# DLRM tower in raw Bass: transpose packs spread over four PSUM banks, second layer in plain fp32, and reordered loads, gathers and lookup moves

A Trainium2 kernel in raw Bass, reviewed for correctness before it was run.

## The reference

~~~python
import numpy as np
import jax
import jax.numpy as jnp
def _softmax(x, axis=-1):
    return jax.nn.softmax(x, axis=axis)
def _gelu(x):
    return jax.nn.gelu(x, approximate=True)
def _silu(x):
    return jax.nn.silu(x)
def _sigmoid(x):
    return jax.nn.sigmoid(x)
def _layernorm(x, axis=-1, eps=1e-05):
    m = jnp.mean(x, axis=axis, keepdims=True)
    v = jnp.var(x, axis=axis, keepdims=True)
    return (x - m) / jnp.sqrt(v + eps)
def _scatter_add(tgt, idx, src, axis=0):
    return tgt.at[idx].add(src)
def _segment_sum(src, seg, n):
    return jax.ops.segment_sum(src, seg, n)
kernel_name = 'mk_dlrm_tower_d1_rec_r8_a98112'
def setup_inputs(seed: int=0):
    np.random.seed(seed)
    _w = jnp.asarray
    def _rec_inputs():
        import jax
        import jax.numpy as jnp
        _tk = jax.random.key(seed)
        ids = jnp.stack([jax.random.randint(jax.random.fold_in(_tk, 200 + f), (2048,), 0, v, jnp.int32) for f, v in enumerate([1000, 1000, 1000, 1000, 1250, 1250, 125000, 1000, 1000, 1000, 1250, 12500, 1000, 1000, 1250, 12500, 1250, 1000, 1250, 1000, 1250, 12500, 1250, 1000, 1000, 12500])], axis=1)
        tbl_0 = 0.05 * jax.random.normal(jax.random.fold_in(_tk, 500 + 0), (1000, 128), jnp.float32)
        tbl_1 = 0.05 * jax.random.normal(jax.random.fold_in(_tk, 500 + 1), (1000, 128), jnp.float32)
        tbl_2 = 0.05 * jax.random.normal(jax.random.fold_in(_tk, 500 + 2), (1000, 128), jnp.float32)
        tbl_3 = 0.05 * jax.random.normal(jax.random.fold_in(_tk, 500 + 3), (1000, 128), jnp.float32)
        tbl_4 = 0.05 * jax.random.normal(jax.random.fold_in(_tk, 500 + 4), (1250, 128), jnp.float32)
        tbl_5 = 0.05 * jax.random.normal(jax.random.fold_in(_tk, 500 + 5), (1250, 128), jnp.float32)
        tbl_6 = 0.05 * jax.random.normal(jax.random.fold_in(_tk, 500 + 6), (125000, 128), jnp.float32)
        tbl_7 = 0.05 * jax.random.normal(jax.random.fold_in(_tk, 500 + 7), (1000, 128), jnp.float32)
        tbl_8 = 0.05 * jax.random.normal(jax.random.fold_in(_tk, 500 + 8), (1000, 128), jnp.float32)
        tbl_9 = 0.05 * jax.random.normal(jax.random.fold_in(_tk, 500 + 9), (1000, 128), jnp.float32)
        tbl_10 = 0.05 * jax.random.normal(jax.random.fold_in(_tk, 500 + 10), (1250, 128), jnp.float32)
        tbl_11 = 0.05 * jax.random.normal(jax.random.fold_in(_tk, 500 + 11), (12500, 128), jnp.float32)
        tbl_12 = 0.05 * jax.random.normal(jax.random.fold_in(_tk, 500 + 12), (1000, 128), jnp.float32)
        tbl_13 = 0.05 * jax.random.normal(jax.random.fold_in(_tk, 500 + 13), (1000, 128), jnp.float32)
        tbl_14 = 0.05 * jax.random.normal(jax.random.fold_in(_tk, 500 + 14), (1250, 128), jnp.float32)
        tbl_15 = 0.05 * jax.random.normal(jax.random.fold_in(_tk, 500 + 15), (12500, 128), jnp.float32)
        tbl_16 = 0.05 * jax.random.normal(jax.random.fold_in(_tk, 500 + 16), (1250, 128), jnp.float32)
        tbl_17 = 0.05 * jax.random.normal(jax.random.fold_in(_tk, 500 + 17), (1000, 128), jnp.float32)
        tbl_18 = 0.05 * jax.random.normal(jax.random.fold_in(_tk, 500 + 18), (1250, 128), jnp.float32)
        tbl_19 = 0.05 * jax.random.normal(jax.random.fold_in(_tk, 500 + 19), (1000, 128), jnp.float32)
        tbl_20 = 0.05 * jax.random.normal(jax.random.fold_in(_tk, 500 + 20), (1250, 128), jnp.float32)
        tbl_21 = 0.05 * jax.random.normal(jax.random.fold_in(_tk, 500 + 21), (12500, 128), jnp.float32)
        tbl_22 = 0.05 * jax.random.normal(jax.random.fold_in(_tk, 500 + 22), (1250, 128), jnp.float32)
        tbl_23 = 0.05 * jax.random.normal(jax.random.fold_in(_tk, 500 + 23), (1000, 128), jnp.float32)
        tbl_24 = 0.05 * jax.random.normal(jax.random.fold_in(_tk, 500 + 24), (1000, 128), jnp.float32)
        tbl_25 = 0.05 * jax.random.normal(jax.random.fold_in(_tk, 500 + 25), (12500, 128), jnp.float32)
        _rk = jax.random.fold_in(_tk, 7)
        r_dense_features = -0.000520686 + 1.00062 * jax.random.normal(jax.random.fold_in(_rk, 101), (2048, 128), jnp.float32)
        W_top1 = 0.0405887 * jax.random.normal(jax.random.fold_in(_tk, 801), (607, 512), jnp.float32)
        W_top2 = 0.0441942 * jax.random.normal(jax.random.fold_in(_tk, 802), (512, 256), jnp.float32)
        W_top3 = 0.0625 * jax.random.normal(jax.random.fold_in(_tk, 803), (256, 1), jnp.float32)
        b_top1 = jnp.zeros((512,), jnp.float32)
        b_top2 = jnp.zeros((256,), jnp.float32)
        return (r_dense_features, ids, tbl_0, tbl_1, tbl_2, tbl_3, tbl_4, tbl_5, tbl_6, tbl_7, tbl_8, tbl_9, tbl_10, tbl_11, tbl_12, tbl_13, tbl_14, tbl_15, tbl_16, tbl_17, tbl_18, tbl_19, tbl_20, tbl_21, tbl_22, tbl_23, tbl_24, tbl_25, W_top1, b_top1, W_top2, b_top2, W_top3)
    r_dense_features, ids, tbl_0, tbl_1, tbl_2, tbl_3, tbl_4, tbl_5, tbl_6, tbl_7, tbl_8, tbl_9, tbl_10, tbl_11, tbl_12, tbl_13, tbl_14, tbl_15, tbl_16, tbl_17, tbl_18, tbl_19, tbl_20, tbl_21, tbl_22, tbl_23, tbl_24, tbl_25, W_top1, b_top1, W_top2, b_top2, W_top3 = _rec_inputs()
    def _L0_rec_setup():
        import jax, jax.numpy as jnp
        import numpy as np
        B, F, D = (2048, 26, 128)
        key = jax.random.key(seed)
        k1, k2 = jax.random.split(key)
        dense_features = jax.random.normal(k1, (B, D), dtype=jnp.float32)
        sparse_features = jax.random.normal(k2, (B, F, D), dtype=jnp.float32)
        return {'dense_features': dense_features, 'sparse_features': sparse_features}
    _L0_rec_all = _L0_rec_setup()
    _L0_rec_in = {k: v for k, v in _L0_rec_all.items() if k in ()}
    del _L0_rec_all
    return {'r_dense_features': r_dense_features, 'ids': ids, 'tbl_0': tbl_0, 'tbl_1': tbl_1, 'tbl_2': tbl_2, 'tbl_3': tbl_3, 'tbl_4': tbl_4, 'tbl_5': tbl_5, 'tbl_6': tbl_6, 'tbl_7': tbl_7, 'tbl_8': tbl_8, 'tbl_9': tbl_9, 'tbl_10': tbl_10, 'tbl_11': tbl_11, 'tbl_12': tbl_12, 'tbl_13': tbl_13, 'tbl_14': tbl_14, 'tbl_15': tbl_15, 'tbl_16': tbl_16, 'tbl_17': tbl_17, 'tbl_18': tbl_18, 'tbl_19': tbl_19, 'tbl_20': tbl_20, 'tbl_21': tbl_21, 'tbl_22': tbl_22, 'tbl_23': tbl_23, 'tbl_24': tbl_24, 'tbl_25': tbl_25, 'W_top1': W_top1, 'b_top1': b_top1, 'W_top2': W_top2, 'b_top2': b_top2, 'W_top3': W_top3}
def reference(r_dense_features, ids, tbl_0, tbl_1, tbl_2, tbl_3, tbl_4, tbl_5, tbl_6, tbl_7, tbl_8, tbl_9, tbl_10, tbl_11, tbl_12, tbl_13, tbl_14, tbl_15, tbl_16, tbl_17, tbl_18, tbl_19, tbl_20, tbl_21, tbl_22, tbl_23, tbl_24, tbl_25, W_top1, b_top1, W_top2, b_top2, W_top3):
    import jax
    import jax.numpy as jnp
    def _L0_rec_ref(dense_features, sparse_features):
        import jax, jax.numpy as jnp
        import numpy as np
        B, F, D = (2048, 26, 128)
        combined = jnp.concatenate([dense_features[:, None, :], sparse_features], axis=1)
        interactions = jnp.einsum('bfd,bgd->bfg', combined, combined)
        iu0, iu1 = np.triu_indices(F + 1, k=1)
        interactions_flat = interactions[:, iu0, iu1]
        return jnp.concatenate([dense_features, interactions_flat], axis=1)
    e = jnp.stack([tbl_0[ids[:, 0]], tbl_1[ids[:, 1]], tbl_2[ids[:, 2]], tbl_3[ids[:, 3]], tbl_4[ids[:, 4]], tbl_5[ids[:, 5]], tbl_6[ids[:, 6]], tbl_7[ids[:, 7]], tbl_8[ids[:, 8]], tbl_9[ids[:, 9]], tbl_10[ids[:, 10]], tbl_11[ids[:, 11]], tbl_12[ids[:, 12]], tbl_13[ids[:, 13]], tbl_14[ids[:, 14]], tbl_15[ids[:, 15]], tbl_16[ids[:, 16]], tbl_17[ids[:, 17]], tbl_18[ids[:, 18]], tbl_19[ids[:, 19]], tbl_20[ids[:, 20]], tbl_21[ids[:, 21]], tbl_22[ids[:, 22]], tbl_23[ids[:, 23]], tbl_24[ids[:, 24]], tbl_25[ids[:, 25]]], axis=1)
    z = _L0_rec_ref(r_dense_features, e)
    z = z.reshape(z.shape[0], -1)
    h = jnp.concatenate([z, r_dense_features], axis=1)
    h = jnp.maximum(h @ W_top1 + b_top1, 0.0)
    h = jnp.maximum(h @ W_top2 + b_top2, 0.0)
    y = h @ W_top3
    return y
_drawn_inputs = setup_inputs
def setup_inputs(seed=0):
    import zlib
    import numpy as np
    out = dict(_drawn_inputs(seed))
    spreads = {'b_top1': (0.0, 0.1), 'b_top2': (0.0, 0.1)}
    factors = {}
    for name, (base, spread) in spreads.items():
        noise = np.random.default_rng([zlib.crc32(name.encode()), seed]).standard_normal(out[name].shape)
        drawn = base * np.exp(spread * noise) if base else spread * noise
        out[name] = jnp.asarray(drawn.astype(out[name].dtype))
    for name, factor in factors.items():
        out[name] = (out[name] * factor).astype(out[name].dtype)
    return out
~~~

## The kernel before

This version passed the check below.

~~~python
import concourse.bass as bass
from concourse import mybir
from contextlib import ExitStack
P = 128
D = 128
BATCH = 2048
TILES = BATCH // P
TURNS = TILES // 2
SPAN = 2 * P
TABLES = 26
SLOTS = TABLES + 1
LOOKUP_TABLES = [0, 1, 2, 3, 7, 8]
LOOKUPS = len(LOOKUP_TABLES)
LOOKUP_ROWS = 1000
BLOCK = 125
BLOCKS = LOOKUP_ROWS // BLOCK
COUPLES = LOOKUPS // 2
HOTS = 3
GATHER_TABLES = [t for t in range(TABLES) if t not in LOOKUP_TABLES]
GATHERS = len(GATHER_TABLES)
ROW_SLOTS = 1 + GATHERS
PACK = 4
PACKS = -(-ROW_SLOTS // PACK)
QUADS = 4
GROUPS = P // QUADS
HALF = GROUPS // 2
GRAM_COLS = SLOTS - 1
COLS = 7
TERMS = COLS + 1
HIDDEN1, HIDDEN2 = 512, 256
CHUNKS1, CHUNKS2 = HIDDEN1 // P, HIDDEN2 // P
STEPS = CHUNKS1 + CHUNKS2 + 1
WIDTH = 1024
W_ITEMS = ["w1", "w1", "w1", "w1 last", "dense", "w2"]
ITEMS = LOOKUPS + len(W_ITEMS)
BANK_ORDER = ([("lookup", t) for t in range(HOTS)] + [("pack", 0, k) for k in range(PACKS)]
              + [("lookup", t) for t in range(HOTS, LOOKUPS)] + [("pack", 1, k) for k in range(PACKS)])
assert len(BANK_ORDER) % 2 == 0 and LOOKUPS == 2 * HOTS
def build(nc, dense, ids, lookup_ids, gather_tables, lookup_tables, w_terms, b1, w2, b2, w3, out):
    fp32, f32r, i32 = mybir.dt.float32, mybir.dt.float32r, mybir.dt.int32
    ACT = mybir.ActivationFunctionType
    ALU = mybir.AluOpType
    with ExitStack() as ctx:
        def sbuf(name, shape, dtype=fp32):
            return ctx.enter_context(nc.sbuf_tensor(name, shape, dtype))
        def psum(name, shape):
            return ctx.enter_context(nc.psum_tensor(name, shape, fp32))
        def sem(name):
            return ctx.enter_context(nc.semaphore(name))
        idx = [sbuf(f"idx{b}", [P, TABLES], i32) for b in range(2)]
        rows = [sbuf(f"rows{b}", [P, ROW_SLOTS, D]) for b in range(2)]
        vecT = sbuf("vecT", [P, SPAN, SLOTS])
        terms_high = sbuf("terms_high", [P, TERMS, SPAN], f32r)
        terms_low = sbuf("terms_low", [P, TERMS, SPAN], f32r)
        h1_high = sbuf("h1_high", [P, CHUNKS1, SPAN], f32r)
        h1_low = sbuf("h1_low", [P, CHUNKS1, SPAN], f32r)
        h2 = sbuf("h2", [P, CHUNKS2, SPAN])
        y = sbuf("y", [1, SPAN])
        w1_high = sbuf("w1_high", [P, TERMS, HIDDEN1], f32r)
        w1_low = sbuf("w1_low", [P, TERMS, HIDDEN1], f32r)
        w_dense = sbuf("w_dense", [P, HIDDEN1])
        w2_high = sbuf("w2_high", [P, CHUNKS1, HIDDEN2], f32r)
        w2_low = sbuf("w2_low", [P, CHUNKS1, HIDDEN2], f32r)
        w3s = sbuf("w3s", [P, CHUNKS2])
        b1s = sbuf("b1s", [P, CHUNKS1])
        b2s = sbuf("b2s", [P, CHUNKS2])
        ident = sbuf("ident", [P, P])
        table_high = [sbuf(f"table_high{t}", [BLOCK, BLOCKS, D], f32r) for t in range(LOOKUPS)]
        table_low = [sbuf(f"table_low{t}", [BLOCK, BLOCKS, D], f32r) for t in range(LOOKUPS)]
        onehot = [sbuf(f"onehot{n}", [BLOCK, BLOCKS, SPAN], f32r) for n in range(HOTS)]
        row_number = sbuf("row_number", [P, BLOCKS])
        lids = sbuf("lids", [LOOKUPS, SPAN], i32)
        lidf = sbuf("lidf", [LOOKUPS, SPAN], f32r)
        pick = sbuf("pick", [LOOKUPS, LOOKUPS, P], f32r)
        stage = [sbuf(f"stage{n}", [P, WIDTH]) for n in range(2)]
        terms = stage[0][:, :].rearrange("p (j s) -> p j s", j=TERMS)
        h1 = stage[1][:, :].rearrange("p (c s) -> p c s", c=CHUNKS1)
        psT = [psum(f"psT{n}", [P, 512]) for n in range(2)]
        psI = [psum(f"psI{n}", [P, 512]) for n in range(2)]
        psG = [psum(f"psG{n}", [P, 512]) for n in range(2)]
        psM = [psum(f"psM{n}", [P, 512]) for n in range(2)]
        idx_in = [sem(f"idx_in{b}") for b in range(2)]
        dense_in = [sem(f"dense_in{b}") for b in range(2)]
        gathered = [sem(f"gathered{b}") for b in range(2)]
        gathering = sem("gathering")
        biases_in = sem("biases_in")
        lids_in = sem("lids_in")
        lids_taken = sem("lids_taken")
        table_in = [sem(f"table_in{t}") for t in range(LOOKUPS)]
        stage_in = [sem(f"stage_in{n}") for n in range(2)]
        ident_zeroed = sem("ident_zeroed")
        ident_ready = sem("ident_ready")
        row_number_ready = sem("row_number_ready")
        pick_ready = sem("pick_ready")
        w_dense_ready = sem("w_dense_ready")
        item_high = sem("item_high")
        item_low = sem("item_low")
        terms_zeroed = sem("terms_zeroed")
        ids_spread = sem("ids_spread")
        onehot_ready = sem("onehot_ready")
        looked_up = sem("looked_up")
        lookup_moved = sem("lookup_moved")
        pack_ready = sem("pack_ready")
        packs_moved = [sem("even_packs_moved"), sem("odd_packs_moved")]
        gram_ready = sem("gram_ready")
        gram_moved = sem("gram_moved")
        terms_high_ready = sem("terms_high_ready")
        terms_low_ready = sem("terms_low_ready")
        mlp_ready = sem("mlp_ready")
        mlp_moved = sem("mlp_moved")
        h1_high_ready = sem("h1_high_ready")
        h1_low_ready = sem("h1_low_ready")
        y_stored = sem("y_stored")
        block = ctx.enter_context(nc.Block())
        def bank(*use):
            return psT[BANK_ORDER.index(use) % 2]
        def pack_slots(k):
            return min(PACK, ROW_SLOTS - k * PACK)
        def raw_table(t):
            return vecT[0:BLOCK, :, :].rearrange("p s v -> p (s v)")[:, t * WIDTH:(t + 1) * WIDTH]
        def item(n):
            raw = stage[n % 2]
            if n < LOOKUPS:
                flat = "p k d -> p (k d)"
                return (raw_table(n), table_high[n][:, :, :].rearrange(flat),
                        table_low[n][:, :, :].rearrange(flat))
            n -= LOOKUPS
            kind = W_ITEMS[n]
            if kind == "w2":
                flat = "p k d -> p (k d)"
                return raw[:, :], w2_high[:, :, :].rearrange(flat), w2_low[:, :, :].rearrange(flat)
            if kind == "dense":
                return w_dense[:, :], w1_high[:, COLS, :], w1_low[:, COLS, :]
            if kind == "w1 last":
                return raw[:, 0:HIDDEN1], w1_high[:, COLS - 1, :], w1_low[:, COLS - 1, :]
            flat = "p j h -> p (j h)"
            return (raw[:, :], w1_high[:, 2 * n:2 * n + 2, :].rearrange(flat),
                    w1_low[:, 2 * n:2 * n + 2, :].rearrange(flat))
        @block.sync
        def _(sp):
            def load(turn, b):
                sp.dma_start(idx[b][:, :], ids[bass.ds(turn * SPAN + b * P, P), :]).then_inc(idx_in[b], 16)
                sp.dma_start(rows[b][:, 0, :], dense[bass.ds(turn * SPAN + b * P, P), :]).then_inc(dense_in[b], 16)
            def load_lids(turn):
                sp.dma_start(lids[:, :], lookup_ids[:, bass.ds(turn * SPAN, SPAN)]).then_inc(lids_in, 16)
            load(0, 0)
            load_lids(0)
            load(0, 1)
            for n in range(ITEMS):
                if n >= LOOKUPS + 2:
                    sp.wait_ge(item_low, n - 1)
                if n < LOOKUPS:
                    src = lookup_tables[n].rearrange("(k p) d -> p k d", p=BLOCK)
                    dst = raw_table(n).rearrange("p (k d) -> p k d", k=BLOCKS)
                elif W_ITEMS[n - LOOKUPS] == "w2":
                    src = w2.rearrange("(k p) n -> p k n", p=P)
                    dst = stage[n % 2][:, :].rearrange("p (k d) -> p k d", k=CHUNKS1)
                else:
                    kind = W_ITEMS[n - LOOKUPS]
                    first = COLS if kind == "dense" else 2 * (n - LOOKUPS)
                    count = 1 if kind == "w1 last" else 2
                    src = w_terms[:, first:first + count, :]
                    dst = stage[n % 2][:, 0:count * HIDDEN1].rearrange("p (j h) -> p j h", j=count)
                sp.dma_start(dst, src).then_inc(table_in[n] if n < LOOKUPS else stage_in[n % 2], 16)
                if n == LOOKUPS + 1:
                    sp.wait_ge(lids_taken, 1)
                    load_lids(1)
            with sp.Fori(1, TURNS - 1) as turn:
                for b in range(2):
                    sp.wait_ge(pack_ready, turn * (2 * PACKS) - (1 - b) * PACKS)
                    load(turn, b)
                sp.wait_ge(lids_taken, turn + 1)
                load_lids(turn + 1)
            for b in range(2):
                sp.wait_ge(pack_ready, (TURNS - 1) * (2 * PACKS) - (1 - b) * PACKS)
                load(TURNS - 1, b)
        @block.gpsimd
        def _(pool):
            def gather(b):
                for s, t in enumerate(gather_tables):
                    f = GATHER_TABLES[s]
                    pool.indirect_dma_start(
                        out=rows[b][:, 1 + s, :], out_offset=None, in_=t,
                        in_offset=bass.IndirectOffsetOnAxis(ap=idx[b][:, f:f + 1], axis=0),
                    ).then_inc(gathered[b], 16)
            pool.memset(ident[:, :], 0.0).then_inc(ident_zeroed, 1)
            pool.iota(row_number[:, :], pattern=[[BLOCK, BLOCKS]], base=0, channel_multiplier=1,
                      allow_small_or_imprecise_dtypes=True).then_inc(row_number_ready, 1)
            pool.wait_ge(ident_zeroed, 1)
            pool.affine_select(out=ident[:, :], in_=ident[:, :], compare_op=ALU.not_equal, fill=1.0,
                               base=0, pattern=[[-1, P]], channel_multiplier=1).then_inc(ident_ready, 1)
            pool.wait_ge(idx_in[0], 16)
            gather(0)
            pool.wait_ge(idx_in[1], 16)
            gather(1)
            with pool.Fori(1, TURNS) as turn:
                for b in range(2):
                    pool.wait_ge(idx_in[b], turn * 16 + 16)
                    pool.sem_inc(gathering, 1)
                    gather(b)
        @block.tensor
        def _(pe):
            def spread_ids(turn, q, first=False):
                if q == 2:
                    pe.wait_ge(onehot_ready, turn * LOOKUPS + 2)
                elif not first:
                    pe.wait_ge(onehot_ready, turn * LOOKUPS)
                for n in range(2):
                    last = pe.matmul(psI[q % 2][:, n * SPAN:(n + 1) * SPAN], pick[:, 2 * q + n, :],
                                     lidf[:, :], start=True, stop=True)
                last.then_inc(ids_spread, 1)
            def wait_packs(turn, b, n):
                each = PACKS // 2
                pe.wait_ge(packs_moved[(n - 1) % 2], turn * (2 * each) + b * each + (n + 1) // 2)
            def bank_empty(turn, *use):
                at = BANK_ORDER.index(use) - 2
                if at >= 0:
                    before = BANK_ORDER[at]
                    if before[0] == "lookup":
                        pe.wait_ge(lookup_moved, turn * LOOKUPS + before[1] + 1)
                    else:
                        wait_packs(turn, before[1], before[2] + 1)
            def look_up(turn, t, first=False):
                bank_empty(turn, "lookup", t)
                if first:
                    pe.wait_ge(item_low, t + 1)
                pe.wait_ge(onehot_ready, turn * LOOKUPS + t + 1)
                o = bank("lookup", t)[:, 0:SPAN]
                for k in range(BLOCKS):
                    hot = onehot[t % HOTS][:, k, :]
                    pe.matmul(o, table_high[t][:, k, :], hot, start=k == 0, stop=False)
                    last = pe.matmul(o, table_low[t][:, k, :], hot, start=False, stop=k == BLOCKS - 1)
                last.then_inc(looked_up, 1)
            def transpose(turn, b):
                pe.wait_ge(gathered[b], turn * (16 * GATHERS) + 16 * GATHERS)
                pe.wait_ge(dense_in[b], turn * 16 + 16)
                for k in range(PACKS):
                    bank_empty(turn, "pack", b, k)
                    for s in range(pack_slots(k)):
                        last = pe.transpose(bank("pack", b, k)[:, s * P:(s + 1) * P],
                                            rows[b][:, k * PACK + s, :], ident[:, :])
                    last.then_inc(pack_ready, 1)
            def gram(turn, b, half, first=False):
                if half == 0:
                    wait_packs(turn, b, PACKS - 1)
                    wait_packs(turn, b, PACKS)
                    pe.wait_ge(lookup_moved, turn * LOOKUPS + LOOKUPS)
                if not first:
                    pe.wait_ge(gram_moved, turn * 4 + 2 * b + half - 1)
                for g in range(HALF):
                    for s in range(QUADS):
                        at = b * P + GROUPS * s + HALF * half + g
                        last = pe.matmul(
                            psG[half][32 * s:32 * s + SLOTS, g * GRAM_COLS:(g + 1) * GRAM_COLS],
                            vecT[:, at, :], vecT[:, at, 1:SLOTS], start=True, stop=True)
                last.then_inc(gram_ready, 1)
            def layer1(m, c):
                if c == 0:
                    pe.wait_ge(terms_high_ready, m * 2 + 2)
                if c >= 2:
                    pe.wait_ge(mlp_moved, m * STEPS + c - 1)
                w = slice(c * P, (c + 1) * P)
                o = psM[c % 2][:, 0:SPAN]
                for j in range(TERMS):
                    pe.matmul(o, w1_high[:, j, w], terms_high[:, j, :], start=j == 0, stop=False)
                    pe.matmul(o, w1_low[:, j, w], terms_high[:, j, :], start=False, stop=False)
                if c == 0:
                    pe.wait_ge(terms_low_ready, m * 2 + 2)
                for j in range(TERMS):
                    last = pe.matmul(o, w1_high[:, j, w], terms_low[:, j, :], start=False, stop=j == TERMS - 1)
                last.then_inc(mlp_ready, 1)
            def layer2(m, c):
                pe.wait_ge(h1_high_ready, m * CHUNKS1 + CHUNKS1)
                w = slice(c * P, (c + 1) * P)
                o = psM[c % 2][:, 0:SPAN]
                for k in range(CHUNKS1):
                    pe.matmul(o, w2_high[:, k, w], h1_high[:, k, :], start=k == 0, stop=False)
                    pe.matmul(o, w2_low[:, k, w], h1_high[:, k, :], start=False, stop=False)
                pe.wait_ge(h1_low_ready, m * CHUNKS1 + CHUNKS1)
                for k in range(CHUNKS1):
                    last = pe.matmul(o, w2_high[:, k, w], h1_low[:, k, :], start=False, stop=k == CHUNKS1 - 1)
                last.then_inc(mlp_ready, 1)
            def layer3(m):
                pe.wait_ge(mlp_moved, m * STEPS + CHUNKS1 + CHUNKS2)
                for k in range(CHUNKS2):
                    last = pe.matmul(psM[0][0:1, 0:SPAN], w3s[:, k:k + 1], h2[:, k, :],
                                     start=k == 0, stop=k == CHUNKS2 - 1)
                last.then_inc(mlp_ready, 1)
            pe.wait_ge(pick_ready, 1)
            pe.wait_ge(lids_taken, 1)
            for q in range(COUPLES):
                spread_ids(0, q, True)
            for t in range(HOTS):
                look_up(0, t, True)
            pe.wait_ge(ident_ready, 1)
            transpose(0, 0)
            for t in range(HOTS, LOOKUPS):
                look_up(0, t, True)
            pe.wait_ge(lids_taken, 2)
            spread_ids(1, 0)
            spread_ids(1, 1)
            gram(0, 0, 0, True)
            gram(0, 0, 1, True)
            transpose(0, 1)
            gram(0, 1, 0)
            gram(0, 1, 1)
            spread_ids(1, 2)
            pe.wait_ge(item_low, ITEMS)
            pe.wait_ge(biases_in, 16 * 3)
            def turn_up_to_packs(turn, more):
                for t in range(HOTS):
                    look_up(turn, t)
                transpose(turn, 0)
                look_up(turn, 3)
                layer1(turn - 1, 0)
                look_up(turn, 4)
                layer1(turn - 1, 1)
                look_up(turn, 5)
                if more:
                    pe.wait_ge(lids_taken, turn + 2)
                    spread_ids(turn + 1, 0)
                    spread_ids(turn + 1, 1)
                gram(turn, 0, 0)
                layer1(turn - 1, 2)
                gram(turn, 0, 1)
                layer1(turn - 1, 3)
                transpose(turn, 1)
            with pe.Fori(1, TURNS - 1) as turn:
                turn_up_to_packs(turn, True)
                layer2(turn - 1, 0)
                spread_ids(turn + 1, 2)
                gram(turn, 1, 0)
                layer2(turn - 1, 1)
                gram(turn, 1, 1)
                layer3(turn - 1)
            last_turn = TURNS - 1
            turn_up_to_packs(last_turn, False)
            gram(last_turn, 1, 0)
            gram(last_turn, 1, 1)
            for m in range(last_turn - 1, last_turn + 1):
                if m == last_turn:
                    pe.wait_ge(mlp_moved, m * STEPS)
                    for c in range(CHUNKS1):
                        layer1(m, c)
                for c in range(CHUNKS2):
                    layer2(m, c)
                layer3(m)
        @block.vector
        def _(dve):
            def pack(turn, b, first=False):
                if not first:
                    dve.wait_ge(gram_moved, turn * 4 - 2 + 2 * b)
                for k in range(0, PACKS, 2):
                    n = pack_slots(k)
                    dve.wait_ge(pack_ready, turn * (2 * PACKS) + b * PACKS + k + 1)
                    dve.tensor_copy(vecT[:, b * P:(b + 1) * P, k * PACK:k * PACK + n],
                                    bank("pack", b, k)[:, 0:n * P].rearrange("d (s p) -> d p s", s=n))\
                       .then_inc(packs_moved[0], 1)
            def make_onehot(turn, t, first=False):
                dve.wait_ge(ids_spread, turn * COUPLES + t // 2 + 1)
                if not first:
                    dve.wait_ge(looked_up, turn * LOOKUPS + t - HOTS + 1)
                for k in range(BLOCKS):
                    last = dve.tensor_scalar(onehot[t % HOTS][:, k, :],
                                             psI[(t // 2) % 2][0:BLOCK, (t % 2) * SPAN:(t % 2 + 1) * SPAN],
                                             row_number[0:BLOCK, k:k + 1], None, ALU.is_equal)
                last.then_inc(onehot_ready, 1)
            def low_item(n):
                raw, high, low = item(n)
                if n >= LOOKUPS and W_ITEMS[n - LOOKUPS] == "dense":
                    both = stage[n % 2]
                    dve.wait_ge(stage_in[n % 2], 16 * ((n - LOOKUPS) // 2 + 1))
                    dve.tensor_tensor(w_dense[:, :], both[:, 0:HIDDEN1], both[:, HIDDEN1:2 * HIDDEN1],
                                      ALU.add).then_inc(w_dense_ready, 1)
                dve.wait_ge(item_high, n + 1)
                dve.tensor_tensor(low, raw, high.bitcast(fp32), ALU.subtract).then_inc(item_low, 1)
            def low_terms(tile, b):
                dve.wait_ge(terms_high_ready, tile + 1)
                at = slice(b * P, (b + 1) * P)
                dve.tensor_tensor(terms_low[:, :, at], terms, terms_high[:, :, at].bitcast(fp32),
                                  ALU.subtract).then_inc(terms_low_ready, 1)
            def low_h1(m, c):
                dve.wait_ge(h1_high_ready, m * CHUNKS1 + c + 1)
                dve.tensor_tensor(h1_low[:, c, :], h1[:, c, :], h1_high[:, c, :].bitcast(fp32),
                                  ALU.subtract).then_inc(h1_low_ready, 1)
            dve.wait_ge(ident_ready, 1)
            dve.tensor_copy(pick[:, :, :],
                            ident[0:LOOKUPS, 0:LOOKUPS].unsqueeze(2).to_broadcast([LOOKUPS, LOOKUPS, P]))\
               .then_inc(pick_ready, 1)
            dve.wait_ge(row_number_ready, 1)
            for t in range(HOTS):
                make_onehot(0, t, True)
                low_item(t)
            for t in range(HOTS, LOOKUPS):
                low_item(t)
            for n in range(LOOKUPS, LOOKUPS + 2):
                low_item(n)
            make_onehot(0, HOTS)
            pack(0, 0, True)
            for t in range(HOTS + 1, LOOKUPS):
                make_onehot(0, t)
            for n in range(LOOKUPS + 2, ITEMS):
                low_item(n)
            dve.wait_ge(item_low, ITEMS)
            dve.memset(terms, 0.0).then_inc(terms_zeroed, 1)
            make_onehot(1, 0)
            make_onehot(1, 1)
            pack(0, 1, True)
            low_terms(0, 0)
            make_onehot(1, 2)
            def one_turn(turn, more):
                make_onehot(turn, 3)
                low_terms(turn * 2 - 1, 1)
                pack(turn, 0)
                make_onehot(turn, 4)
                make_onehot(turn, 5)
                low_h1(turn - 1, 0)
                low_h1(turn - 1, 1)
                if more:
                    make_onehot(turn + 1, 0)
                low_h1(turn - 1, 2)
                if more:
                    make_onehot(turn + 1, 1)
                low_h1(turn - 1, 3)
                pack(turn, 1)
                low_terms(turn * 2, 0)
            with dve.Fori(1, TURNS - 1) as turn:
                one_turn(turn, True)
                make_onehot(turn + 1, 2)
            one_turn(TURNS - 1, False)
            low_terms(TURNS * 2 - 1, 1)
            for c in range(CHUNKS1):
                low_h1(TURNS - 1, c)
        @block.scalar
        def _(act):
            def take_lids(turn, first=False):
                act.wait_ge(lids_in, turn * 16 + 16)
                if not first:
                    act.wait_ge(ids_spread, turn * COUPLES)
                act.activation(lidf[:, :], lids[:, :], ACT.Copy).then_inc(lids_taken, 1)
            def high_item(n):
                raw, high, _ = item(n)
                if n >= LOOKUPS and W_ITEMS[n - LOOKUPS] == "dense":
                    act.wait_ge(w_dense_ready, 1)
                elif n < LOOKUPS:
                    act.wait_ge(table_in[n], 16)
                else:
                    act.wait_ge(stage_in[n % 2], 16 * ((n - LOOKUPS) // 2 + 1))
                act.activation(high, raw, ACT.Copy).then_inc(item_high, 1)
            def move_lookup(turn, t):
                act.wait_ge(looked_up, turn * LOOKUPS + t + 1)
                act.activation(vecT[:, :, ROW_SLOTS + t], bank("lookup", t)[:, 0:SPAN], ACT.Copy)\
                   .then_inc(lookup_moved, 1)
            def pack(turn, b):
                for k in range(1, PACKS, 2):
                    n = pack_slots(k)
                    act.wait_ge(pack_ready, turn * (2 * PACKS) + b * PACKS + k + 1)
                    act.activation(vecT[:, b * P:(b + 1) * P, k * PACK:k * PACK + n],
                                   bank("pack", b, k)[:, 0:n * P].rearrange("d (s p) -> d p s", s=n), ACT.Copy)\
                       .then_inc(packs_moved[1], 1)
            def spread(turn, b, half, first=False):
                if half == 0 and not first:
                    act.wait_ge(terms_low_ready, turn * 2 + b)
                act.wait_ge(gram_ready, turn * 4 + 2 * b + half + 1)
                if half == 0:
                    act.activation(terms[:, COLS, :], vecT[:, b * P:(b + 1) * P, 0], ACT.Copy)
                for r in range(QUADS):
                    n = min(COLS, GRAM_COLS - COLS * r)
                    for s in range(QUADS):
                        at = GROUPS * s + HALF * half
                        last = act.activation(
                            terms[32 * r:32 * r + SLOTS, 0:n, at:at + HALF],
                            psG[half][32 * s:32 * s + SLOTS, 0:HALF * GRAM_COLS]
                            .rearrange("f (g v) -> f v g", v=GRAM_COLS)[:, COLS * r:COLS * r + n, :], ACT.Copy)
                last.then_inc(gram_moved, 1)
            def high_terms(turn, b, first=False):
                act.wait_ge(gram_moved, turn * 4 + 2 * b + 2)
                if not first:
                    act.wait_ge(mlp_ready, (turn - 1) * STEPS + CHUNKS1)
                act.activation(terms_high[:, :, b * P:(b + 1) * P], terms, ACT.Copy).then_inc(terms_high_ready, 1)
            def relu1(m, c):
                act.wait_ge(mlp_ready, m * STEPS + c + 1)
                act.activation(h1[:, c, :], psM[c % 2][:, 0:SPAN], ACT.Relu, bias=b1s[:, c:c + 1])\
                   .then_inc(mlp_moved, 1)
                act.wait_ge(mlp_moved, m * STEPS + c + 1)
                act.activation(h1_high[:, c, :], h1[:, c, :], ACT.Copy).then_inc(h1_high_ready, 1)
            def relu2(m, c):
                act.wait_ge(mlp_ready, m * STEPS + CHUNKS1 + c + 1)
                act.activation(h2[:, c, :], psM[c % 2][:, 0:SPAN], ACT.Relu, bias=b2s[:, c:c + 1])\
                   .then_inc(mlp_moved, 1)
            def store_y(m):
                act.wait_ge(mlp_ready, m * STEPS + STEPS)
                act.wait_ge(y_stored, m * 16 + 16)
                act.activation(y[:, :], psM[0][0:1, 0:SPAN], ACT.Copy).then_inc(mlp_moved, 1)
                act.wait_ge(mlp_moved, m * STEPS + STEPS)
                act.dma_start(out[:, bass.ds(m * SPAN, SPAN)], y[:, :]).then_inc(y_stored, 16)
            act.sem_inc(y_stored, 16)
            act.dma_start(w3s[:, :], w3).then_inc(biases_in, 16)
            act.dma_start(b1s[:, :], b1).then_inc(biases_in, 16)
            act.dma_start(b2s[:, :], b2).then_inc(biases_in, 16)
            take_lids(0, True)
            for n in range(LOOKUPS):
                high_item(n)
            take_lids(1)
            for n in range(LOOKUPS, LOOKUPS + 2):
                high_item(n)
            act.wait_ge(item_low, LOOKUPS)
            for t in range(HOTS):
                move_lookup(0, t)
            pack(0, 0)
            for t in range(HOTS, LOOKUPS):
                move_lookup(0, t)
            for n in range(LOOKUPS + 2, ITEMS):
                high_item(n)
            act.wait_ge(biases_in, 16 * 3)
            act.wait_ge(terms_zeroed, 1)
            spread(0, 0, 0, True)
            spread(0, 0, 1)
            high_terms(0, 0, True)
            pack(0, 1)
            spread(0, 1, 0)
            spread(0, 1, 1)
            high_terms(0, 1, True)
            def turn_up_to_packs(turn, more):
                if more:
                    take_lids(turn + 1)
                for t in range(HOTS):
                    move_lookup(turn, t)
                pack(turn, 0)
                move_lookup(turn, 3)
                relu1(turn - 1, 0)
                move_lookup(turn, 4)
                relu1(turn - 1, 1)
                move_lookup(turn, 5)
                spread(turn, 0, 0)
                relu1(turn - 1, 2)
                spread(turn, 0, 1)
                relu1(turn - 1, 3)
                high_terms(turn, 0)
                pack(turn, 1)
            with act.Fori(1, TURNS - 1) as turn:
                turn_up_to_packs(turn, True)
                relu2(turn - 1, 0)
                spread(turn, 1, 0)
                relu2(turn - 1, 1)
                spread(turn, 1, 1)
                high_terms(turn, 1)
                store_y(turn - 1)
            last_turn = TURNS - 1
            turn_up_to_packs(last_turn, False)
            spread(last_turn, 1, 0)
            spread(last_turn, 1, 1)
            high_terms(last_turn, 1)
            for m in range(last_turn - 1, last_turn + 1):
                if m == last_turn:
                    for c in range(CHUNKS1):
                        relu1(m, c)
                for c in range(CHUNKS2):
                    relu2(m, c)
                store_y(m)
            act.wait_ge(y_stored, 16 * (TURNS + 1))
def kernel(**inputs):
    import numpy as np
    import concourse.bacc as bacc
    from concourse.bass_utils import run_bass_kernel_spmd
    nc = bacc.Bacc("TRN2", target_bir_lowering=False, num_devices=1)
    arrays = {}
    def give(name, a):
        a = np.ascontiguousarray(a)
        arrays[name] = a
        return nc.dram_tensor(name, a.shape, mybir.dt.from_np(a.dtype), kind="ExternalInput").ap()
    vector_of_slot = [0] + [1 + t for t in GATHER_TABLES + LOOKUP_TABLES]
    w1 = np.asarray(inputs["W_top1"])
    n_pairs = SLOTS * (SLOTS - 1) // 2
    row_of_pair = {}
    for f in range(SLOTS):
        for g in range(f + 1, SLOTS):
            row_of_pair[f, g] = D + len(row_of_pair)
    w_terms = np.zeros((P, COLS + 2, HIDDEN1), w1.dtype)
    for f in range(SLOTS):
        for g in range(f + 1, SLOTS):
            r, j = divmod(g - 1, COLS)
            u, v = sorted((vector_of_slot[f], vector_of_slot[g]))
            w_terms[32 * r + f, j] = w1[row_of_pair[u, v]]
    w_terms[:, COLS] = w1[:D]
    w_terms[:, COLS + 1] = w1[D + n_pairs:]
    ids = np.asarray(inputs["ids"])
    out = nc.dram_tensor("y_out", (1, BATCH), mybir.dt.float32, kind="ExternalOutput").ap()
    build(nc,
          give("dense", inputs["r_dense_features"]), give("ids", ids),
          give("lookup_ids", ids[:, LOOKUP_TABLES].T),
          [give(f"tbl_{t}", inputs[f"tbl_{t}"]) for t in GATHER_TABLES],
          [give(f"tbl_{t}", inputs[f"tbl_{t}"]) for t in LOOKUP_TABLES],
          give("w_terms", w_terms),
          give("b1", np.asarray(inputs["b_top1"]).reshape(CHUNKS1, P).T),
          give("w2", inputs["W_top2"]),
          give("b2", np.asarray(inputs["b_top2"]).reshape(CHUNKS2, P).T),
          give("w3", np.asarray(inputs["W_top3"]).reshape(CHUNKS2, P).T),
          out)
    r = run_bass_kernel_spmd(nc, [arrays], core_ids=[0])
    return r.results[0]["y_out"].reshape(BATCH, 1)
~~~

## The change

The change lets the transposed row packs use the two Gram banks as well as the two transpose banks, so that fewer packs queue behind lookups. It drops the high/low split of the second layer and multiplies `h1` by `w2s` directly in fp32, which frees SBUF and removes ScalarE and VectorE work. The index load is released as soon as the previous gathers have landed, while dense rows and gathers wait for the transposes. The first three lookup moves of the next turn go to the tail of the ScalarE loop so that the next transposes start earlier.

~~~diff
--- before.py
+++ after.py
@@ -30,12 +30,13 @@
 HIDDEN1, HIDDEN2 = 512, 256
 CHUNKS1, CHUNKS2 = HIDDEN1 // P, HIDDEN2 // P
 STEPS = CHUNKS1 + CHUNKS2 + 1
 WIDTH = 1024
-W_ITEMS = ["w1", "w1", "w1", "w1 last", "dense", "w2"]
+W_ITEMS = ["w1", "w1", "w1", "w1 last", "dense"]
 ITEMS = LOOKUPS + len(W_ITEMS)
-BANK_ORDER = ([("lookup", t) for t in range(HOTS)] + [("pack", 0, k) for k in range(PACKS)]
-              + [("lookup", t) for t in range(HOTS, LOOKUPS)] + [("pack", 1, k) for k in range(PACKS)])
+T_PACKS = [2, 3]
+BANK_ORDER = ([("lookup", t) for t in range(HOTS)] + [("pack", 0, k) for k in T_PACKS]
+              + [("lookup", t) for t in range(HOTS, LOOKUPS)] + [("pack", 1, k) for k in T_PACKS])
 assert len(BANK_ORDER) % 2 == 0 and LOOKUPS == 2 * HOTS
 def build(nc, dense, ids, lookup_ids, gather_tables, lookup_tables, w_terms, b1, w2, b2, w3, out):
     fp32, f32r, i32 = mybir.dt.float32, mybir.dt.float32r, mybir.dt.int32
     ACT = mybir.ActivationFunctionType
@@ -51,17 +52,14 @@
         rows = [sbuf(f"rows{b}", [P, ROW_SLOTS, D]) for b in range(2)]
         vecT = sbuf("vecT", [P, SPAN, SLOTS])
         terms_high = sbuf("terms_high", [P, TERMS, SPAN], f32r)
         terms_low = sbuf("terms_low", [P, TERMS, SPAN], f32r)
-        h1_high = sbuf("h1_high", [P, CHUNKS1, SPAN], f32r)
-        h1_low = sbuf("h1_low", [P, CHUNKS1, SPAN], f32r)
         h2 = sbuf("h2", [P, CHUNKS2, SPAN])
         y = sbuf("y", [1, SPAN])
         w1_high = sbuf("w1_high", [P, TERMS, HIDDEN1], f32r)
         w1_low = sbuf("w1_low", [P, TERMS, HIDDEN1], f32r)
         w_dense = sbuf("w_dense", [P, HIDDEN1])
-        w2_high = sbuf("w2_high", [P, CHUNKS1, HIDDEN2], f32r)
-        w2_low = sbuf("w2_low", [P, CHUNKS1, HIDDEN2], f32r)
+        w2s = sbuf("w2s", [P, CHUNKS1, HIDDEN2])
         w3s = sbuf("w3s", [P, CHUNKS2])
         b1s = sbuf("b1s", [P, CHUNKS1])
         b2s = sbuf("b2s", [P, CHUNKS2])
         ident = sbuf("ident", [P, P])
@@ -82,9 +80,9 @@
         idx_in = [sem(f"idx_in{b}") for b in range(2)]
         dense_in = [sem(f"dense_in{b}") for b in range(2)]
         gathered = [sem(f"gathered{b}") for b in range(2)]
         gathering = sem("gathering")
-        biases_in = sem("biases_in")
+        constants_in = sem("constants_in")
         lids_in = sem("lids_in")
         lids_taken = sem("lids_taken")
         table_in = [sem(f"table_in{t}") for t in range(LOOKUPS)]
         stage_in = [sem(f"stage_in{n}") for n in range(2)]
@@ -107,14 +105,14 @@
         terms_high_ready = sem("terms_high_ready")
         terms_low_ready = sem("terms_low_ready")
         mlp_ready = sem("mlp_ready")
         mlp_moved = sem("mlp_moved")
-        h1_high_ready = sem("h1_high_ready")
-        h1_low_ready = sem("h1_low_ready")
         y_stored = sem("y_stored")
         block = ctx.enter_context(nc.Block())
         def bank(*use):
-            return psT[BANK_ORDER.index(use) % 2]
+            if use in BANK_ORDER:
+                return psT[BANK_ORDER.index(use) % 2]
+            return psG[use[2] % 2]
         def pack_slots(k):
             return min(PACK, ROW_SLOTS - k * PACK)
         def raw_table(t):
             return vecT[0:BLOCK, :, :].rearrange("p s v -> p (s v)")[:, t * WIDTH:(t + 1) * WIDTH]
@@ -125,11 +123,8 @@
                 return (raw_table(n), table_high[n][:, :, :].rearrange(flat),
                         table_low[n][:, :, :].rearrange(flat))
             n -= LOOKUPS
             kind = W_ITEMS[n]
-            if kind == "w2":
-                flat = "p k d -> p (k d)"
-                return raw[:, :], w2_high[:, :, :].rearrange(flat), w2_low[:, :, :].rearrange(flat)
             if kind == "dense":
                 return w_dense[:, :], w1_high[:, COLS, :], w1_low[:, COLS, :]
             if kind == "w1 last":
                 return raw[:, 0:HIDDEN1], w1_high[:, COLS - 1, :], w1_low[:, COLS - 1, :]
@@ -137,25 +132,25 @@
             return (raw[:, :], w1_high[:, 2 * n:2 * n + 2, :].rearrange(flat),
                     w1_low[:, 2 * n:2 * n + 2, :].rearrange(flat))
         @block.sync
         def _(sp):
-            def load(turn, b):
+            def load_idx(turn, b):
                 sp.dma_start(idx[b][:, :], ids[bass.ds(turn * SPAN + b * P, P), :]).then_inc(idx_in[b], 16)
+            def load_dense(turn, b):
                 sp.dma_start(rows[b][:, 0, :], dense[bass.ds(turn * SPAN + b * P, P), :]).then_inc(dense_in[b], 16)
             def load_lids(turn):
                 sp.dma_start(lids[:, :], lookup_ids[:, bass.ds(turn * SPAN, SPAN)]).then_inc(lids_in, 16)
-            load(0, 0)
+            load_idx(0, 0)
             load_lids(0)
-            load(0, 1)
+            load_idx(0, 1)
+            load_dense(0, 0)
+            load_dense(0, 1)
             for n in range(ITEMS):
                 if n >= LOOKUPS + 2:
                     sp.wait_ge(item_low, n - 1)
                 if n < LOOKUPS:
                     src = lookup_tables[n].rearrange("(k p) d -> p k d", p=BLOCK)
                     dst = raw_table(n).rearrange("p (k d) -> p k d", k=BLOCKS)
-                elif W_ITEMS[n - LOOKUPS] == "w2":
-                    src = w2.rearrange("(k p) n -> p k n", p=P)
-                    dst = stage[n % 2][:, :].rearrange("p (k d) -> p k d", k=CHUNKS1)
                 else:
                     kind = W_ITEMS[n - LOOKUPS]
                     first = COLS if kind == "dense" else 2 * (n - LOOKUPS)
                     count = 1 if kind == "w1 last" else 2
@@ -164,17 +159,20 @@
                 sp.dma_start(dst, src).then_inc(table_in[n] if n < LOOKUPS else stage_in[n % 2], 16)
                 if n == LOOKUPS + 1:
                     sp.wait_ge(lids_taken, 1)
                     load_lids(1)
+            def loads(turn, more):
+                for b in range(2):
+                    sp.wait_ge(gathered[b], turn * (16 * GATHERS))
+                    load_idx(turn, b)
+                    sp.wait_ge(pack_ready, turn * (2 * PACKS) - (1 - b) * PACKS)
+                    load_dense(turn, b)
+                    if b == 0 and more:
+                        sp.wait_ge(lids_taken, turn + 1)
+                        load_lids(turn + 1)
             with sp.Fori(1, TURNS - 1) as turn:
-                for b in range(2):
-                    sp.wait_ge(pack_ready, turn * (2 * PACKS) - (1 - b) * PACKS)
-                    load(turn, b)
-                sp.wait_ge(lids_taken, turn + 1)
-                load_lids(turn + 1)
-            for b in range(2):
-                sp.wait_ge(pack_ready, (TURNS - 1) * (2 * PACKS) - (1 - b) * PACKS)
-                load(TURNS - 1, b)
+                loads(turn, True)
+            loads(TURNS - 1, False)
         @block.gpsimd
         def _(pool):
             def gather(b):
                 for s, t in enumerate(gather_tables):
@@ -195,8 +193,9 @@
             gather(1)
             with pool.Fori(1, TURNS) as turn:
                 for b in range(2):
                     pool.wait_ge(idx_in[b], turn * 16 + 16)
+                    pool.wait_ge(pack_ready, turn * (2 * PACKS) - (1 - b) * PACKS)
                     pool.sem_inc(gathering, 1)
                     gather(b)
         @block.tensor
         def _(pe):
@@ -211,9 +210,16 @@
                 last.then_inc(ids_spread, 1)
             def wait_packs(turn, b, n):
                 each = PACKS // 2
                 pe.wait_ge(packs_moved[(n - 1) % 2], turn * (2 * each) + b * each + (n + 1) // 2)
-            def bank_empty(turn, *use):
+            def bank_empty(turn, *use, first=False):
+                if use not in BANK_ORDER:
+                    b, k = use[1:]
+                    if k >= PACK:
+                        wait_packs(turn, b, k - PACK + 1)
+                    elif b == 1 or not first:
+                        pe.wait_ge(gram_moved, turn * 4 + 2 * b - 1 + k % 2)
+                    return
                 at = BANK_ORDER.index(use) - 2
                 if at >= 0:
                     before = BANK_ORDER[at]
                     if before[0] == "lookup":
@@ -230,24 +236,22 @@
                     hot = onehot[t % HOTS][:, k, :]
                     pe.matmul(o, table_high[t][:, k, :], hot, start=k == 0, stop=False)
                     last = pe.matmul(o, table_low[t][:, k, :], hot, start=False, stop=k == BLOCKS - 1)
                 last.then_inc(looked_up, 1)
-            def transpose(turn, b):
+            def transpose(turn, b, first=False):
                 pe.wait_ge(gathered[b], turn * (16 * GATHERS) + 16 * GATHERS)
                 pe.wait_ge(dense_in[b], turn * 16 + 16)
                 for k in range(PACKS):
-                    bank_empty(turn, "pack", b, k)
+                    bank_empty(turn, "pack", b, k, first=first)
                     for s in range(pack_slots(k)):
                         last = pe.transpose(bank("pack", b, k)[:, s * P:(s + 1) * P],
                                             rows[b][:, k * PACK + s, :], ident[:, :])
                     last.then_inc(pack_ready, 1)
-            def gram(turn, b, half, first=False):
+            def gram(turn, b, half):
                 if half == 0:
                     wait_packs(turn, b, PACKS - 1)
                     wait_packs(turn, b, PACKS)
                     pe.wait_ge(lookup_moved, turn * LOOKUPS + LOOKUPS)
-                if not first:
-                    pe.wait_ge(gram_moved, turn * 4 + 2 * b + half - 1)
                 for g in range(HALF):
                     for s in range(QUADS):
                         at = b * P + GROUPS * s + HALF * half + g
                         last = pe.matmul(
@@ -269,17 +273,12 @@
                 for j in range(TERMS):
                     last = pe.matmul(o, w1_high[:, j, w], terms_low[:, j, :], start=False, stop=j == TERMS - 1)
                 last.then_inc(mlp_ready, 1)
             def layer2(m, c):
-                pe.wait_ge(h1_high_ready, m * CHUNKS1 + CHUNKS1)
-                w = slice(c * P, (c + 1) * P)
-                o = psM[c % 2][:, 0:SPAN]
+                pe.wait_ge(mlp_moved, m * STEPS + CHUNKS1)
                 for k in range(CHUNKS1):
-                    pe.matmul(o, w2_high[:, k, w], h1_high[:, k, :], start=k == 0, stop=False)
-                    pe.matmul(o, w2_low[:, k, w], h1_high[:, k, :], start=False, stop=False)
-                pe.wait_ge(h1_low_ready, m * CHUNKS1 + CHUNKS1)
-                for k in range(CHUNKS1):
-                    last = pe.matmul(o, w2_high[:, k, w], h1_low[:, k, :], start=False, stop=k == CHUNKS1 - 1)
+                    last = pe.matmul(psM[c % 2][:, 0:SPAN], w2s[:, k, c * P:(c + 1) * P], h1[:, k, :],
+                                     start=k == 0, stop=k == CHUNKS1 - 1)
                 last.then_inc(mlp_ready, 1)
             def layer3(m):
                 pe.wait_ge(mlp_moved, m * STEPS + CHUNKS1 + CHUNKS2)
                 for k in range(CHUNKS2):
@@ -292,22 +291,22 @@
                 spread_ids(0, q, True)
             for t in range(HOTS):
                 look_up(0, t, True)
             pe.wait_ge(ident_ready, 1)
-            transpose(0, 0)
+            transpose(0, 0, True)
             for t in range(HOTS, LOOKUPS):
                 look_up(0, t, True)
             pe.wait_ge(lids_taken, 2)
             spread_ids(1, 0)
             spread_ids(1, 1)
-            gram(0, 0, 0, True)
-            gram(0, 0, 1, True)
+            gram(0, 0, 0)
+            gram(0, 0, 1)
             transpose(0, 1)
             gram(0, 1, 0)
             gram(0, 1, 1)
             spread_ids(1, 2)
             pe.wait_ge(item_low, ITEMS)
-            pe.wait_ge(biases_in, 16 * 3)
+            pe.wait_ge(constants_in, 16 * 4)
             def turn_up_to_packs(turn, more):
                 for t in range(HOTS):
                     look_up(turn, t)
                 transpose(turn, 0)
@@ -378,12 +377,8 @@
                 dve.wait_ge(terms_high_ready, tile + 1)
                 at = slice(b * P, (b + 1) * P)
                 dve.tensor_tensor(terms_low[:, :, at], terms, terms_high[:, :, at].bitcast(fp32),
                                   ALU.subtract).then_inc(terms_low_ready, 1)
-            def low_h1(m, c):
-                dve.wait_ge(h1_high_ready, m * CHUNKS1 + c + 1)
-                dve.tensor_tensor(h1_low[:, c, :], h1[:, c, :], h1_high[:, c, :].bitcast(fp32),
-                                  ALU.subtract).then_inc(h1_low_ready, 1)
             dve.wait_ge(ident_ready, 1)
             dve.tensor_copy(pick[:, :, :],
                             ident[0:LOOKUPS, 0:LOOKUPS].unsqueeze(2).to_broadcast([LOOKUPS, LOOKUPS, P]))\
                .then_inc(pick_ready, 1)
@@ -409,29 +404,22 @@
             low_terms(0, 0)
             make_onehot(1, 2)
             def one_turn(turn, more):
                 make_onehot(turn, 3)
+                pack(turn, 0)
                 low_terms(turn * 2 - 1, 1)
-                pack(turn, 0)
                 make_onehot(turn, 4)
                 make_onehot(turn, 5)
-                low_h1(turn - 1, 0)
-                low_h1(turn - 1, 1)
                 if more:
                     make_onehot(turn + 1, 0)
-                low_h1(turn - 1, 2)
-                if more:
                     make_onehot(turn + 1, 1)
-                low_h1(turn - 1, 3)
                 pack(turn, 1)
                 low_terms(turn * 2, 0)
             with dve.Fori(1, TURNS - 1) as turn:
                 one_turn(turn, True)
                 make_onehot(turn + 1, 2)
             one_turn(TURNS - 1, False)
             low_terms(TURNS * 2 - 1, 1)
-            for c in range(CHUNKS1):
-                low_h1(TURNS - 1, c)
         @block.scalar
         def _(act):
             def take_lids(turn, first=False):
                 act.wait_ge(lids_in, turn * 16 + 16)
@@ -481,10 +469,8 @@
             def relu1(m, c):
                 act.wait_ge(mlp_ready, m * STEPS + c + 1)
                 act.activation(h1[:, c, :], psM[c % 2][:, 0:SPAN], ACT.Relu, bias=b1s[:, c:c + 1])\
                    .then_inc(mlp_moved, 1)
-                act.wait_ge(mlp_moved, m * STEPS + c + 1)
-                act.activation(h1_high[:, c, :], h1[:, c, :], ACT.Copy).then_inc(h1_high_ready, 1)
             def relu2(m, c):
                 act.wait_ge(mlp_ready, m * STEPS + CHUNKS1 + c + 1)
                 act.activation(h2[:, c, :], psM[c % 2][:, 0:SPAN], ACT.Relu, bias=b2s[:, c:c + 1])\
                    .then_inc(mlp_moved, 1)
@@ -494,11 +480,12 @@
                 act.activation(y[:, :], psM[0][0:1, 0:SPAN], ACT.Copy).then_inc(mlp_moved, 1)
                 act.wait_ge(mlp_moved, m * STEPS + STEPS)
                 act.dma_start(out[:, bass.ds(m * SPAN, SPAN)], y[:, :]).then_inc(y_stored, 16)
             act.sem_inc(y_stored, 16)
-            act.dma_start(w3s[:, :], w3).then_inc(biases_in, 16)
-            act.dma_start(b1s[:, :], b1).then_inc(biases_in, 16)
-            act.dma_start(b2s[:, :], b2).then_inc(biases_in, 16)
+            act.dma_start(w3s[:, :], w3).then_inc(constants_in, 16)
+            act.dma_start(b1s[:, :], b1).then_inc(constants_in, 16)
+            act.dma_start(b2s[:, :], b2).then_inc(constants_in, 16)
+            act.dma_start(w2s[:, :, :], w2.rearrange("(k p) n -> p k n", p=P)).then_inc(constants_in, 16)
             take_lids(0, True)
             for n in range(LOOKUPS):
                 high_item(n)
             take_lids(1)
@@ -511,9 +498,9 @@
             for t in range(HOTS, LOOKUPS):
                 move_lookup(0, t)
             for n in range(LOOKUPS + 2, ITEMS):
                 high_item(n)
-            act.wait_ge(biases_in, 16 * 3)
+            act.wait_ge(constants_in, 16 * 4)
             act.wait_ge(terms_zeroed, 1)
             spread(0, 0, 0, True)
             spread(0, 0, 1)
             high_terms(0, 0, True)
@@ -521,13 +508,11 @@
             spread(0, 1, 0)
             spread(0, 1, 1)
             high_terms(0, 1, True)
             def turn_up_to_packs(turn, more):
+                pack(turn, 0)
                 if more:
                     take_lids(turn + 1)
-                for t in range(HOTS):
-                    move_lookup(turn, t)
-                pack(turn, 0)
                 move_lookup(turn, 3)
                 relu1(turn - 1, 0)
                 move_lookup(turn, 4)
                 relu1(turn - 1, 1)
@@ -537,16 +522,21 @@
                 spread(turn, 0, 1)
                 relu1(turn - 1, 3)
                 high_terms(turn, 0)
                 pack(turn, 1)
+            for t in range(HOTS):
+                move_lookup(1, t)
             with act.Fori(1, TURNS - 1) as turn:
                 turn_up_to_packs(turn, True)
                 relu2(turn - 1, 0)
                 spread(turn, 1, 0)
                 relu2(turn - 1, 1)
                 spread(turn, 1, 1)
                 high_terms(turn, 1)
+                move_lookup(turn + 1, 0)
                 store_y(turn - 1)
+                for t in range(1, HOTS):
+                    move_lookup(turn + 1, t)
             last_turn = TURNS - 1
             turn_up_to_packs(last_turn, False)
             spread(last_turn, 1, 0)
             spread(last_turn, 1, 1)
~~~

## The check

The check is the build for the chip, then a run in the instruction-level simulator with its race detector on. The run must end, and the outputs must be finite and agree with the reference within bounds. The ways it can end:

A. it passes
B. a data race: two accesses to the same memory (SBUF, PSUM or DRAM) that nothing orders, a PSUM bank conflict among them
C. a semaphore race: a wait that different increments can meet, or an increment or clear that is not ordered with a wait and can change what the wait sees
D. deadlock or hang: instructions wait on each other for ever, whether the build finds the cycle, the simulator stops, or the run times out
E. NaN or inf turns up in an output or on the way
F. wrong values: finite, but they differ from the reference by more than the check allows
G. a read of memory that was never written or still holds another tile's data, or an access out of bounds
H. the build refuses the kernel: no space, an operand or instruction that the hardware rules do not allow, or a check of the builder such as low-precision accumulation
I. the chip stops the program with an error

## The review, before the run

**psG, now shared by packs 0, 1, 4, 5 and the Gram products.** Before pack 0 or 1, PE waits `gram_moved >= turn * 4 + 2 * b - 1 + k % 2`. After `spread(turn, b-1, half)` the count is `turn*4 + 2b - 1 + half`, so each bank waits for exactly its own last reader. For b=0 this resolves to the previous turn's `spread(turn-1, 1, half)`.

Packs 4 and 5 wait through `wait_packs(turn, b, k - PACK + 1)`, which is n=1 on the even semaphore and n=2 on the odd one. `gram` lost its own wait, but at half 0 it waits for all three even and all three odd packs, so both banks are drained. Only turn 0, b=0 skips the wait, when the banks are unused. `spread` reads columns 0..415 of 27 rows per quadrant, and `gram` writes all of these with `start=True`.

**psT.** `BANK_ORDER` has 10 entries:
- Bank 0 holds lookup0, lookup2, pack(0,3), lookup4, pack(1,2).
- Bank 1 holds lookup1, pack(0,2), lookup3, lookup5, pack(1,3).

Each entry waits for the one two places back. Lookups 0 and 1 have no wait, but `gram(turn-1, 1, 0)` already waited for all packs.

**psM[0] between `store_y` and the next `layer1`.** `layer1(m, 0)` has no wait of its own for the bank. This place deserves the least trust, because `move_lookup(turn + 1, 0)` now precedes `store_y(turn - 1)`. The cover comes from pack(0,2), which waits `lookup_moved >= turn*6 + 2`. That is `move_lookup(turn, 1)`, issued after `store_y`, and `store_y` waits on its own `mlp_moved`. `layer1` follows that transpose on PE, so it is ordered.

**h1.** `layer2` waits `mlp_moved >= m*7 + 4`, so all four relus have landed. `relu1(m+1, 0)` waits `mlp_ready >= (m+1)*7 + 1`, which comes after `layer2(m)` in PE order. `h1` aliases `stage[1]`, whose last use is item 9. PE waits `item_low >= 11` before any `layer1`.

**Loads and gathers.** SP waits `gathered[b] >= turn*320` before rewriting `idx[b]`. That is 20 gathers of 16 per turn, and the next turn's gathers cannot start until this load lands, so the total is unambiguous. Pool now waits on `pack_ready` itself before overwriting `rows[b]`: `turn*12 - 6` for b=0 and `turn*12` for b=1. Dense rows use the same thresholds. `load_lids(turn+1)` waits `lids_taken >= turn+1`.

**Deadlock.** ScalarE at `move_lookup(turn+1, 0)` needs PE to pass `layer3(turn-1)`. That needs only `relu2(turn-1, 1)`, which is earlier on ScalarE. PE then needs `make_onehot(turn+1, 0)`, already earlier on VectorE. The loops have different trip counts (7 on Pool, 6 elsewhere) and meet only through semaphores.

VectorE's `pack(turn, 0)` before `low_terms(2*turn-1, 1)` is safe, because `transpose(turn, 0)` precedes `layer1(turn-1, 0)` on PE and does not need those terms. `take_lids(turn+1)` after `pack(turn, 0)` is safe, because it is first needed by `spread_ids(turn+1, 0)` after `look_up(turn, 5)`.

In the prologue, `transpose(0, 1)` waits for `spread(0, 0, *)`. That needs `terms_zeroed` and item 10, neither of which depends on that transpose.

**vecT.** `move_lookup(turn+1, *)` comes after `spread(turn, 1, 1)`, which waited for all four Grams of the turn. The PSUM skill page requires engines to be kept apart by bank and quadrant. The waits above do that for `psG`, `psT` and `psM[0]`.

**Trips.** Lookup moves cover all of turn 0 and t=0..2 of turn 1 in the prologue, 2..7 (t=0..2) in loop tails, and t=3..5 in each body. The count is 48. `ITEMS` is 11, and dense is item 10 on `stage[0]` with wait 48, which matches its third load.

**Constants and numerics.** Four DMAs give 64, and both waits ask for 64. `w2s[p, k, n] = w2[k*128+p, n]` matches the layout of `h1`. Full fp32 is at least as accurate as the split. SBUF use falls.

Chances: A 89%, B 4%, C 1%, D 3%, E 0.5%, F 1%, G 0.5%, H 1%, I 0%.

Forecast: A

## The result

The version passed the check.

## Why

All traces below are by reading. The run shows only that the version ended with acceptable outputs and no reported race.

**Psum banks shared by packs and Gram products.** `bank` sends packs 0 and 4 to `psG[0]` and packs 1 and 5 to `psG[1]`.
- Packs 0 and 1 wait on `pe.wait_ge(gram_moved, turn * 4 + 2 * b - 1 + k % 2)`. For b=1 that is `turn*4+1` and `turn*4+2`, the counts after `spread(turn, 0, 0)` and `spread(turn, 0, 1)`.
- Packs 4 and 5 wait through `wait_packs(turn, b, k - PACK + 1)` until packs 0 and 1 have moved.
- `gram` could drop its own `gram_moved` wait because at half 0 it waits for all three even and all three odd packs. Those packs were themselves held until the earlier spreads had finished.

For b=1, a `gram_moved` count one lower for pack 1 would let a transpose overwrite `psG[1]` while `spread` still reads it. For b=0, `look_up(turn, 2)` has already waited for `move_lookup(turn, 0)`, which follows `spread(turn-1, 1, 1)` on ScalarE.

**Rows under the gathers.** The index load's own wait is now `sp.wait_ge(gathered[b], turn * (16 * GATHERS))`. An arrived index therefore no longer proves that the transposes have left `rows[b]`. The new Pool line `pool.wait_ge(pack_ready, turn * (2 * PACKS) - (1 - b) * PACKS)` restores that. With six packs it asks for `turn*12-6` for b=0 and `turn*12` for b=1, which are the last transposes of the previous turn's tile. Without this line, gathers could overwrite rows that PE is still reading.

**`psM[0]` between `store_y` and `layer1`.** `layer1(turn-1, 0)` has no bank wait, but it follows `transpose(turn, 0)`. Three waits inside that transpose cover it:
- Pack (0,2) needs `lookup_moved >= turn*6+2`, and `move_lookup(turn, 1)` follows `store_y(turn-2)` on ScalarE.
- Pack (0,3) needs `lookup_moved >= turn*6+3`, and `move_lookup(turn, 2)` follows `store_y(turn-2)` too.
- Pack (0,5) needs `packs_moved[1] >= turn*6+1`, raised by ScalarE's `pack(turn, 0)`, which comes later still.

`look_up(turn, 2)` alone would not cover it, since `move_lookup(turn, 0)` precedes `store_y`. Moving `layer1` ahead of the transpose would lose all three covers. It would also close a cycle: VectorE, with `pack(turn, 0)` now ahead of `low_terms(turn * 2 - 1, 1)`, would wait for the transposes. PE would wait inside `layer1` for `terms_low_ready`.

**Lookup moves at the loop tail.** `move_lookup(turn + 1, t)` writes `vecT` after `spread(turn, 1, 1)`, which waited for the last Gram of the turn. The count is 6 for turn 0, 3 before the loop, 6 in each of six trips and 3 after it. That makes 48, which is 8 turns of 6.

**Second layer.** `layer2` waits for `mlp_moved >= m*7+4`, so all four relus are complete. `h1` lies in `stage[1]`, last used by item 9, and PE waits `item_low >= 11` first. Four constant DMAs give 64, which both waits demand in full.

The evidence does not settle how close the output lies to the error bound or whether the change is faster. It also does not show which waits are redundant. No version with one left out was run.

## On a chip

The simulator pass does not show timing on the chip. The PSUM skill page says that two engines on one bank and quadrant at the same time raise an error and can return wrong data, so the new sharing of `psG` depends on the waits in the code; no chip run is shown.

## The review in hindsight

The forecast was right. The deciding step was tying each reuse of `psG` to its exact last reader, "so each bank waits for exactly its own last reader", together with the Pool thresholds `turn*12 - 6` and `turn*12`.

One flaw is small. The review gave `psM[0]` the least trust and named pack (0,2) as its cover. It did not mention the further covers later on PE: pack (0,3) waits for `move_lookup(turn, 2)` and pack (0,5) waits for ScalarE's `pack(turn, 0)`, both of which follow `store_y` in program order. The place was safer than the ranking implied.

The index load and gather split deserved more weight. There an old implied ordering was really removed, and one added line replaces it.

## What to carry to other kernels

When a load is released earlier, list every buffer that its old wait protected indirectly, and find the line that now protects each one. When two uses come to share a PSUM bank, write the bank's users in issue order and match each wait count to the last reader before it. When a drain moves past another instruction on its engine, recheck the consumers that relied on that program order, and check the waits for a cycle in both directions.
